# A change to a kernel

A Trainium2 kernel in raw Bass. Each change is traced through the code before it is run; then its result is given, and at the end why.

## The inputs

From the reference program:

~~~python
kernel_name = 'mk_flamingo_gated_d1_seqx_r4_a57a69'
~~~

The reference program's inputs, by name, type and shape:

~~~text
x: float32 [1, 2048, 256]
ctx_1024: float32 [1, 1601, 256]
mask_1x1xSxS2_bk0: bool [1, 1, 2048, 1601]
g_xattn: float32 [1]
g_ffn: float32 [1]
L0_xattn_Wq: float32 [256, 1024]
L0_xattn_Wk: float32 [256, 1024]
L0_xattn_Wv: float32 [256, 1024]
L0_xattn_Wo: float32 [1024, 256]
L0_ffn_Wg: float32 [8, 256]
L0_ffn_W1: float32 [8, 512, 256]
L0_ffn_W2: float32 [8, 512, 256]
L0_ffn_W3: float32 [8, 256, 512]
~~~

## The kernel

This version passes the check below. Parts that the changes do not touch are left out, as marked.

~~~python
from contextlib import ExitStack
import concourse.bass as bass
from concourse import mybir
F32 = mybir.dt.float32
F32R = mybir.dt.float32r
BF16 = mybir.dt.bfloat16
I32 = mybir.dt.int32
U8 = mybir.dt.uint8
ALU = mybir.AluOpType
ACT = mybir.ActivationFunctionType
AX = mybir.AxisListType
P = 128
S = 2048
SK = 1601
D = 256
H = 16
HD = 64
KT = D // P
NT = S // P
PAIR = 2 * P
NI = NT // 2
LOW0 = 32
UNITS = 2 * H
# ... lines 24 to 27 left out
NS = 4
# ... lines 29 to 36 left out
EPS = 1e-5
NE = 8
FH = 512
HT = FH // P
REGION = S + P
NG = 2 * S // P + NE - 1
# ... lines 43 to 48 stand in the diff
    return b * BK, LASTK if last else BK, EVEN if last else BK, STRIP if last else BK // NS
def build(nc, x, ctxT, mask, g_xattn, g_ffn, Wq, Wk, Wv, Wo, WgT, W1T, W2T, W3T, out):
    with ExitStack() as ctx:
        def sb(name, shape, dt, scope=ctx):
            return scope.enter_context(nc.sbuf_tensor(name, shape, dt))
        def psum(name):
            return ctx.enter_context(nc.psum_tensor(name, [P, 512], F32))
        def sem(name):
            return ctx.enter_context(nc.semaphore(name))
        xs = sb("xs", [P, NT, D], F32)
        xnT = sb("xnT", [P, KT, S], F32)
        ident = sb("ident", [P, P], F32)
        ones = sb("ones", [P, P], F32)
        before = sb("before", [P, P], F32)
        stat = sb("stat", [P, 4, NT], F32)
        gates = sb("gates", [P, 2], F32)
        tanh_g = sb("tanh_g", [P, 2], F32)
        halves = sb("halves", [P, NT, 6], F32)
        mean_var = sb("mean_var", [P, NT, 2], F32)
        word_max = sb("word_max", [P, 2, NT], F32)
        rowflag = sb("rowflag", [P, 4], F32)
        plainflag = sb("plainflag", [1, 1], I32)
        wg_sb = sb("wg_sb", [P, KT, NE], F32)
        rank = sb("rank", [P, NE], F32)
        number = sb("number", [P, NE], F32)
# ... lines 74 to 79 stand in the diff
            q_parts = sb("q_parts", [P, H, PAIR], F32R, attn)
            wq_sb = sb("wq_sb", [P, KT, H * HD], F32, attn)
            wo_sb = sb("wo_sb", [P, H // 2, D], F32, attn)
            with ExitStack() as fast:
# ... lines 84 to 95 left out
                probs = sb("probs", [P, 2, LASTP], F32, fast)
                probsT = sb("probsT", [STRIP, 2, NS, 2, PAIR], F32R, fast)
                oT = sb("oT", [P, 4, PAIR], F32, fast)
                neg_max = sb("neg_max", [P, 2], F32, fast)
# ... lines 100 to 105 stand in the diff
                g_ctxT = sb("g_ctxT", [P, KT, SKP], F32, slow)
                g_v = sb("g_v", [STRIP, NB * NS, H, VW], F32, slow)
                g_wv = sb("g_wv", [P, KT, H * HD], F32, slow)
# ... lines 109 to 119 left out
                g_min = sb("g_min", [P, 8], F32, slow)
        with ExitStack() as ffn:
# ... lines 122 to 140 stand in the diff
            sched_s = sb("sched_s", [1, 2, NSCHED], F32, ffn)
# ... lines 142 to 148 stand in the diff
            silu = sb("silu", [P, FH], F32, ffn)
            gated = sb("gated", [P, FH], F32, ffn)
            gatedT = sb("gatedT", [P, HT, P], F32, ffn)
            yg = sb("yg", [P, 2, D], F32, ffn)
        ps_s = [psum("ps_s0"), psum("ps_s1")]
        ps_t = [psum("ps_t0"), psum("ps_t1")]
        ps_o = [psum("ps_o0"), psum("ps_o1")]
        ps_a, ps_b = psum("ps_a"), psum("ps_b")
# ... lines 157 to 160 left out
        const_ready, pads_ready = sem("const_ready"), sem("pads_ready")
# ... lines 162 to 175 left out
        wo_ps, x2_ready = sem("wo_ps"), sem("x2_ready")
        attention_done = sem("attention_done")
        stored = sem("stored")
        carried = sem("carried")
        g_w_in, g_mask_in, g_bias_ready, g_pads = sem("g_w_in"), sem("g_mask_in"), sem("g_bias_ready"), sem("g_pads")
        g_v_ps, g_v_ready, g_staged = sem("g_v_ps"), sem("g_v_ready"), sem("g_staged")
        g_k_ps, g_khi_ready, g_klo_ready = sem("g_k_ps"), sem("g_khi_ready"), sem("g_klo_ready")
        g_scores_ready, g_masked_ready, g_min_ready = sem("g_scores_ready"), sem("g_masked_ready"), sem("g_min_ready")
# ... lines 184 to 195 stand in the diff
        xg_in = [sem(f"xg{n}_in") for n in range(RING)]
        xgT_ps, xgT_ready = sem("xgT_ps"), sem("xgT_ready")
# ... lines 198 to 201 left out
        wg_in = sem("wg_in")
        x_regrouped = nc.dram_tensor("x_regrouped", (NOWHERE + P, XW), F32, kind="Internal").ap()
# ... lines 204 to 209 stand in the diff
            eng.wait_ge(w_in, W_ALL)
            eng.wait_ge(k_lo_ready, H)
            eng.wait_ge(v_lo_ready, 2 * NS)
            eng.wait_ge(biases_ready, NM)
            eng.wait_ge(pads_set, 1)
        def last_block_only(eng):
            eng.wait_ge(flag_ready, 1)
            return eng.value_load(plainflag[0:1, 0:1], min_val=0, max_val=1) == 1
# ... lines 218 to 220 left out
        ENGINES = 5
        CONSTS = 10
        @block.sync
        def _(sp):
# ... lines 225 to 239 left out
            with sp.If(last_block_only(sp)):
# ... lines 241 to 243 left out
                with sp.Fori(1, NI) as i:
                    for half in range(2):
                        sp.wait_ge(masked_ready, UNITS * i - UNITS + H * (half + 1))
                        sp.dma_start(bias_cur[:, half, :, :], biases[:, bass.ds(2 * i, 2), :]).then_inc(bias_in[half], 16)
                sp.nop().then_inc(attention_done, 1)
            with sp.Else():
# ... lines 250 to 253 left out
                with sp.Fori(0, NT) as i:
                    sp.wait_ge(g_bias_ready, i + 1)
# ... lines 256 to 265 stand in the diff
            sp.wait_ge(pads_made, 2)
            sp.dma_start(out[S:, :], pads[:, 0:D]).then_inc(stored, 16)
            sp.dma_start(x_regrouped[NOWHERE:, :], pads[:, :]).then_inc(padded, 16)
            sp.wait_ge(sched_ready, 1)
            for e in range(NE):
                row = sp.value_load(pad_row[0:1, e:e + 1], min_val=0, max_val=(NE - 1) * REGION + S)
                sp.dma_start(x_regrouped[bass.ds(row, P), :], pads[:, :]).then_inc(padded, 16)
            sp.wait_ge(padded, 16 * (NE + 1))
            sp.wait_ge(scattered, 16 * 2 * NT)
# ... lines 275 to 290 left out
        def _(pool):
# ... lines 292 to 295 left out
            pool.memset(ident[:, :], 0.0).then_inc(const_ready, 1)
            pool.wait_ge(const_ready, 1)
# ... lines 298 to 303 stand in the diff
                               pattern=[[1, P]], channel_multiplier=-1).then_inc(const_ready, 1)
            for tile, base, step, n in ((rank, NE, -1, NE), (number, 0, 1, NE), (fill, 0, P, NT), (turn, 0, 1, NSCHED)):
                pool.iota(tile[:, :], pattern=[[step, n]], base=base, channel_multiplier=0,
                          allow_small_or_imprecise_dtypes=True).then_inc(const_ready, 1)
            pool.iota(row_no[:, :], pattern=[[P, NT + 1]], base=0, channel_multiplier=1,
                      allow_small_or_imprecise_dtypes=True).then_inc(const_ready, 1)
            for c in range(NM):
                pool.wait_ge(mask_in[c % 2], 16 * (c // 2 + 1))
                pool.tensor_scalar(biases[:, c * MT:(c + 1) * MT, :], mask8[:, c % 2, :, LAST0:SK], -MASKED, MASKED,
                                   ALU.mult, ALU.add).then_inc(biases_ready, 1)
# ... lines 314 to 316 left out
            with pool.If(last_block_only(pool)):
# ... lines 318 to 327 left out
                pool.nop().then_inc(attention_done, 1)
            with pool.Else():
                settled(pool)
                pool.memset(g_ctxT[:, :, SK:], 0.0).then_inc(g_pads, 1)
                pool.memset(g_v[:, :, :, HD:], 1.0).then_inc(g_pads, 1)
# ... lines 333 to 353 stand in the diff
            pool.wait_ge(stored, 5 * 16)
            def add_tile(i, k):
# ... lines 356 to 360 left out
                if not isinstance(s, int):
                    pool.sem_inc(carried, 1)
                pool.indirect_dma_start(out=out, out_offset=bass.IndirectOffsetOnAxis(ap=ids[:, k % RING:k % RING + 1], axis=0),
                                        in_=yg[:, k % 2, :], in_offset=None, compute_op=ALU.add).then_inc(added, 16)
# ... lines 365 to 372 left out
        def _(act):
# ... lines 374 to 382 left out
            for c in range(0, 8, 2):
                act.wait_ge(xnT_ps, c + 1)
                k, t0 = c % 2, 4 * (c // 2)
                act.copy(xnT[:, k, t0 * P:(t0 + 4) * P], ps_t[0][:, :]).then_inc(xnT_act, 1)
                for half in range(2):
                    act.wait_ge(v_ps, c + half + 1)
                    act.copy(v_parts[:, c // 2, 8 * half:8 * half + 8, 0, :],
                             ps_s[half][0:STRIP, :].rearrange("p (h d) -> p h d", h=8)).then_inc(v_hi_ready, 1)
            act.wait_ge(g_in, 32)
            act.activation(tanh_g[:, :], gates[:, :], ACT.Tanh).then_inc(tanh_ready, 1)
            def q_high_parts(b, batch, odd, bank=ps_a):
                act.wait_ge(q_ps, batch + 1)
# ... lines 395 to 400 stand in the diff
            def fast_attention():
                def exps(i, k):
                    n = UNITS * i + k
# ... lines 404 to 409 left out
                def high_inverses(i, g):
                    act.wait_ge(invT_ps, 4 * i + g + 1)
                    act.copy(invT[0:4, :], ps_b[0:4, 0:PAIR]).then_inc(invT_hi, 1)
# ... lines 413 to 419 left out
                def output_of_low_v(i, h):
# ... lines 421 to 424 left out
                    act.copy(oT[p0:p0 + HD, h // 2 % 4, :], ps_o[h % 2][HD:P, 0:PAIR]).then_inc(o_low, 1)
                def step(i, j, last=False):
                    if not (last and j + 5 >= UNITS):
                        exps(i, j + 5)
                    if j + 4 >= 0 and not (last and j + 4 >= UNITS):
                        high_probs(i, j + 4)
                    if j >= 0 and j % 2 == 1:
                        output_of_low_v(i, j // 2)
                    if j >= 0 and j % 8 == 4:
                        high_inverses(i, j // 8)
                    if j >= 0 and j % 8 == 6 and not last:
# ... lines 436 to 441 stand in the diff
                    step(0, j)
                with act.Fori(1, NI - 1) as i:
                    for j in range(UNITS):
# ... lines 445 to 447 left out
                act.wait_ge(probs_ready, UNITS * NI)
                act.wait_ge(o_low, H * NI)
                act.nop().then_inc(attention_done, 1)
            with act.If(last_block_only(act)):
                fast_attention()
            def full_attention():
                settled(act)
                act.sem_inc(g_probsT_ready, 1)
                for c in range(2 * NB * NS):
                    act.wait_ge(g_v_ps, c + 1)
                    half, w = c % 2, block_of(c // 2 // NS)[3]
                    act.copy(g_v[0:w, c // 2, 8 * half:8 * half + 8, 0:HD],
                             ps_s[half][0:w, :].rearrange("p (h d) -> p h d", h=8)).then_inc(g_v_ready, 1)
                with act.Fori(0, NT) as i:
                    for half in range(2):
                        act.wait_ge(q_ps, 2 * i + half + 5)
                        src = ps_a[:, :].rearrange("p (c n) -> p c n", c=4)
                        act.copy(q_parts[0:HD, 8 * half:8 * half + 8:2, 0:P], src[0:HD]).then_inc(q_hi, 1)
                        act.copy(q_parts[HD:P, 8 * half + 1:8 * half + 8:2, 0:P], src[HD:P]).then_inc(q_hi, 1)
                    with act.Fori(0, H) as h:
# ... lines 468 to 474 left out
                        for b in range(NB):
                            w = block_of(b)[3]
                            act.wait_ge(g_probsT_ps, NB * n + b + 1)
                            act.copy(g_probsT[0:w, :], ps_t[0][0:w, :]).then_inc(g_probsT_ready, 1)
                    for half in range(2):
                        act.wait_ge(g_oT_ps, 2 * i + half + 1)
                        act.copy(g_oT[:, 4 * half:4 * half + 4, :],
                                 [ps_b, ps_a][half][:, :].rearrange("p (c n) -> p c n", c=4)).then_inc(g_oT_ready, 1)
                act.wait_ge(g_oT_ready, 2 * NT)
# ... lines 484 to 501 stand in the diff
                   .then_inc(xgT_ready, 1)
            def silu_of(s):
# ... lines 504 to 506 left out
                act.activation(silu[:, :], ps_s[0][:, :], ACT.Silu).then_inc(silu_ready, 1)
            def copy_gatedT(s):
# ... lines 509 to 511 left out
                act.copy(gatedT[:, :, :], ps_t[0][:, :].rearrange("p (k n) -> p k n", k=HT)).then_inc(gatedT_ready, 1)
# ... lines 513 to 529 left out
        def _(dve):
            def rows(col):
                return stat[:, col, :].unsqueeze(2).to_broadcast([P, NT, D])
# ... lines 533 to 536 left out
            def q_low_parts(b, batch, odd, bank=ps_a):
                dve.wait_ge(q_hi, 2 * batch + odd + 1)
                src = bank[:, :].rearrange("p (c n) -> p c n", c=2)
# ... lines 540 to 574 left out
            for c in range(1, 8, 2):
                dve.wait_ge(xnT_ps, c + 1)
                k, t0 = c % 2, 4 * (c // 2)
                dve.tensor_copy(xnT[:, k, t0 * P:(t0 + 4) * P], ps_t[1][:, :]).then_inc(xnT_dve, 1)
                for half in range(2):
                    dve.wait_ge(v_hi_ready, c + half)
                    v = v_parts[:, c // 2, 8 * half:8 * half + 8, :, :]
                    dve.tensor_tensor(v[:, :, 1, :], ps_s[half][0:STRIP, :].rearrange("p (h d) -> p h d", h=8),
                                      v[:, :, 0, :], ALU.subtract).then_inc(v_lo_ready, 1)
# ... lines 584 to 586 left out
            dve.tensor_reduce(rowflag[:, 0:1], word_max[:, 0, 0:NM], AX.X, ALU.max).then_inc(flag_step, 1)
            dve.tensor_reduce(rowflag[:, 1:2], word_max[:, 1, :], AX.X, ALU.min).then_inc(flag_step, 1)
            dve.wait_ge(flag_step, 2)
            dve.tensor_scalar(rowflag[:, 2:3], rowflag[:, 0:1], 0.0, None, ALU.is_equal).then_inc(flag_step, 1)
# ... lines 591 to 596 stand in the diff
            dve.wait_ge(flag_sum, 1)
            dve.tensor_scalar(plainflag[:, :], ps_o[0][0:1, 0:1], float(P), None, ALU.is_equal)\
               .then_inc(flag_ready, 1)
            def fast_attention():
                def mask_and_max(i, k):
                    n = UNITS * i + k
                    if k % H == 0:
                        dve.wait_ge(bias_in[k % UNITS // H], 16 * (i + k // UNITS) + 16)
# ... lines 605 to 632 left out
                def output(i, h):
# ... lines 634 to 636 left out
                    dve.tensor_tensor(dst, ps_o[h % 2][0:HD, 0:PAIR], dst, ALU.add).then_inc(oT_ready, 1)
                def residual(i, g):
                    dve.wait_ge(wo_ps, 4 * i + g + 1)
                    two = xs[:, bass.ds(2 * i, 2), :]
                    dve.scalar_tensor_tensor(out=two, in0=ps_b[:, :].rearrange("p (t d) -> p t d", t=2),
                                             scalar=tanh_g[:, 0:1], in1=two, op0=ALU.mult, op1=ALU.add)\
                       .then_inc(x2_ready, 1)
# ... lines 644 to 649 stand in the diff
                        low_probs(i, j + 4)
                    if j >= 0 and j % 2 == 1:
                        output(i, j // 2)
                    if j >= 0 and j % 8 == 5:
                        low_inverses(i, j // 8)
                    if j >= 0 and j % 8 == 7:
                        normalise(i, j // 8)
                    if j >= 0 and j % 8 == 6 and not last:
# ... lines 658 to 669 stand in the diff
                with dve.Fori(1, NI - 1) as i:
                    for j in range(UNITS):
                        step(i, j)
                for j in range(UNITS):
# ... lines 674 to 679 stand in the diff
            def full_attention():
                settled(dve)
                for free in (g_klo_ready, g_masked_ready, g_o_ready, g_x2_ready, g_bias_ready):
                    dve.sem_inc(free, 1)
                dve.wait_ge(g_w_in, 48)
                with dve.Fori(0, NT) as i:
# ... lines 686 to 688 left out
                    for half in range(2):
                        dve.wait_ge(q_hi, 4 * i + 2 * half + 10)
                        src = ps_a[:, :].rearrange("p (c n) -> p c n", c=4)
# ... lines 692 to 698 left out
                    with dve.Fori(0, H) as h:
# ... lines 700 to 704 left out
                        for b in range(NB):
                            k0, keys, even, _ = block_of(b)
# ... lines 707 to 716 left out
                        dve.tensor_reduce(g_min[:, 4:5], g_min[:, 0:NB], AX.X, ALU.min).then_inc(g_min_ready, 1)
                        dve.wait_ge(g_pv_block, NB * n + NB + 1)
                        dve.reciprocal(g_min[:, 5:6], ps_o[0][:, HD:VW]).then_inc(g_inv_ready, 1)
                        dve.wait_ge(g_inv_ready, n + 1)
                        dve.tensor_scalar(o_rows[:, bass.ds(h * HD, HD)], ps_o[0][:, 0:HD], g_min[:, 5:6], None,
                                          ALU.mult).then_inc(g_o_ready, 1)
                    dve.wait_ge(g_wo_ps, i + 1)
# ... lines 724 to 798 stand in the diff
            for shift in (1, 2, 4):
                a, b = tiles[:, src, :], tiles[:, src + 1, :] if src < 2 else tiles[:, 0, :]
                step(dve.tensor_copy(b[:, 0:shift], a[:, 0:shift]))
                step(dve.tensor_tensor(b[:, shift:], a[:, shift:], a[:, 0:NE - shift], ALU.add))
                src = (src + 1) % 3
            ends = tiles[0:1, src, :]
            def spread(v):
                return v.unsqueeze(1).to_broadcast([1, NSCHED, NE])
# ... lines 807 to 858 left out
        def _(pe):
# ... lines 860 to 871 left out
            for c in range(8):
                s, half, k, t0 = c // 2, c % 2, c % 2, 4 * (c // 2)
# ... lines 874 to 883 left out
                for k in range(KT):
                    mm = pe.matmul(ps_s[c % 2][0:STRIP, :], ctx_last[:, k, s * STRIP:(s + 1) * STRIP],
                                   wv_sb[:, k, half * 512:(half + 1) * 512], start=(k == 0), stop=(k == KT - 1))
                mm.then_inc(v_ps, 1)
# ... lines 888 to 893 stand in the diff
            pe.wait_ge(xnT_dve, 4)
            for b in range(4):
                if b >= 2:
                    pe.wait_ge(q_split, 2 * b - 2)
                for pair in (2 * b, 2 * b + 1):
                    for k in range(KT):
                        mm = project_q(pair, k, 0, [ps_a, ps_b][b % 2])
# ... lines 901 to 906 stand in the diff
                pe.wait_ge(head_of_set, 5)
                def scores(i, k):
                    n, h, t = UNITS * i + k, k // 2 % H, k % 2
# ... lines 910 to 915 left out
                    pe.matmul(ps_s[t][:, 0:EVEN], q, k_lo[:, h, :], start=False, stop=True).then_inc(scores_ready, 1)
# ... lines 917 to 925 left out
                def probs_v(i, h, part):
                    if part == 0:
                        pe.wait_ge(probsT_lo, UNITS * i + 2 * h + 2)
# ... lines 929 to 936 left out
                    if part == 1:
# ... lines 938 to 943 stand in the diff
                        mm = pe.transpose(ps_b[0:4, t * P:(t + 1) * P], inv_sum[:, t, :], ident[:, :])
# ... lines 945 to 966 left out
                def step(i, j, last=False):
                    if not (last and j + 6 >= UNITS):
                        scores(i, j + 6)
                    if j + 4 >= 0 and not (last and j + 4 >= UNITS):
                        transposes(i, j + 4)
                    if j >= 0 and j % 2 == 0:
# ... lines 973 to 978 stand in the diff
                        spread_inverses(i, j // 8)
                    if j >= 9 and j % 8 == 1:
                        out_projection(i, j // 8 - 1)
                    if j == 1 and not first(i, 1):
                        out_projection(i - 1, 3)
                    if j >= 0 and not last:
                        next_queries(i, j)
# ... lines 986 to 997 left out
            def full_attention():
# ... lines 999 to 1011 left out
                with pe.Fori(0, NT) as i:
# ... lines 1013 to 1023 left out
                    with pe.Fori(0, H) as h:
                        n = H * i + h
                        pe.wait_ge(g_staged, 3 * n + 3)
                        for b in range(NB):
                            k0, keys, even, _ = block_of(b)
# ... lines 1029 to 1040 left out
                        for b in range(NB):
                            k0, _, _, w = block_of(b)
# ... lines 1043 to 1060 left out
                    for p in range(H // 2):
                        mm = pe.matmul(ps_b[:, 0:D], g_oT[:, p, :], wo_sb[:, p, :], start=(p == 0), stop=(p == H // 2 - 1))
                    mm.then_inc(g_wo_ps, 1)
                pe.wait_ge(g_wo_ps, NT)
# ... lines 1065 to 1091 stand in the diff
                if not (isinstance(s, int) and s == 0):
                    pe.wait_ge(xgT_ready, s)
                for c in range(KT):
# ... lines 1095 to 1179 left out
~~~

## The check

Each version is built for the chip and then run in the instruction-level simulator with its race detector on. The run must end, and the outputs must be finite and agree with the reference within bounds. A version can fail by a data race, a semaphore race, a deadlock, NaN or inf, wrong values, a read of memory that it has not written, or a refusal by the build. The simulator fills memory that was never written with NaN and refuses most reads of bytes that still belong to an earlier tile.

## Change 1, to the kernel above

~~~diff
--- before.py
+++ after.py
@@ -43,6 +43,7 @@
 NSCHED = NG
 NOWHERE = NE * REGION
 W_COL, ID_COL, XW = D, D + 1, D + 2
+RSQRT_BITS = float(0x5f3759df)
 RING = 4
 def block_of(b):
     last = b == NB - 1
@@ -74,6 +75,20 @@
         row_no = sb("row_no", [P, NT + 1], F32)
         fill = sb("fill", [P, NT], F32)
         turn = sb("turn", [P, NSCHED], F32)
+        pads = sb("pads", [P, XW], F32)
+        var = sb("var", [P, 3, 2], F32)
+        logits = sb("logits", [P, 2, NE], F32)
+        work = sb("work", [P, 2, 2, NE], F32)
+        won = sb("won", [P, 2, NE], F32)
+        pick = sb("pick", [P, 2], F32)
+        chosen = sb("chosen", [P, 2, 2, NE], F32)
+        both = sb("both", [P, 2, NE], F32)
+        top = sb("top", [P, 2, 2], F32)
+        gap = sb("gap", [P, 3, 2], F32)
+        counts = sb("counts", [P, 2, 2, NE], F32)
+        taken = sb("taken", [P, NE], F32)
+        place_f = sb("place_f", [P, 2, NE], F32)
+        place = sb("place", [P, 2, 2], I32)
         with ExitStack() as attn:
             with ExitStack() as early:
                 wk2_sb = sb("wk2_sb", [P, KT, H, 2, HD], F32, early)
@@ -100,6 +115,8 @@
                 sum_exp = sb("sum_exp", [P, 2, 2, 4], F32, fast)
                 inv_sum = sb("inv_sum", [P, 2, 4], F32, fast)
                 invT = sb("invT", [LOW0 + 4, PAIR], F32R, fast)
+                rows = sb("rows", [P, 2, 2, XW], F32, fast)
+                rowsT = sb("rowsT", [P, 2, KT, P], F32, fast)
                 head_of_f = sb("head_of_f", [LOW0 + 4, 2, 2, HD], F32, fast)
                 head_of = sb("head_of", [LOW0 + 4, 2, 2, HD], F32R, fast)
             with ExitStack() as slow:
@@ -122,19 +139,7 @@
             w1_sb = sb("w1_sb", [P, KT, NE, FH], F32, ffn)
             w2_sb = sb("w2_sb", [P, KT, NE, FH], F32, ffn)
             w3_sb = sb("w3_sb", [P, HT, NE, D], F32, ffn)
-            xn2 = sb("xn2", [P, 2, NT, XW], F32, ffn)
-            sq2 = sb("sq2", [P, NT, D], F32, ffn)
-            chosen = sb("chosen", [P, 2, NT, NE], F32, ffn)
-            logits = sb("logits", [P, NT, NE], F32, ffn)
-            work = sb("work", [P, NT, NE], F32, ffn)
-            both = sb("both", [P, NT, NE], F32, ffn)
-            sums = sb("sums", [P, 2, NT, NE], F32, ffn)
-            place_f = sb("place_f", [P, NT, NE], F32, ffn)
-            top = sb("top", [P, 2, NT], F32, ffn)
-            pick = sb("pick", [P, NT], F32, ffn)
-            weight = sb("weight", [P, 2, NT], F32, ffn)
-            denom = sb("denom", [P, 2, NT], F32, ffn)
-            place = sb("place", [P, 2, NT], I32, ffn)
+            total = sb("total", [P, NE], F32, ffn)
             tiles = sb("tiles", [P, 4, NE], F32, ffn)
             has_tile = sb("has_tile", [P, NE, NT], F32, ffn)
             sched_f = sb("sched_f", [1, 4, NSCHED, NE], F32, ffn)
@@ -142,7 +147,6 @@
             sched = sb("sched", [1, 2, NSCHED], I32, ffn)
             pad_row_f = sb("pad_row_f", [1, NE], F32, ffn)
             pad_row = sb("pad_row", [1, NE], I32, ffn)
-            pads = sb("pads", [P, XW], F32, ffn)
             xg = sb("xg", [P, RING, XW], F32, ffn)
             ids = sb("ids", [P, RING], I32, ffn)
             xgT = sb("xgT", [P, 2, KT, P], F32, ffn)
@@ -184,12 +188,15 @@
         g_probs_ready, g_probsT_ps, g_probsT_ready = sem("g_probs_ready"), sem("g_probsT_ps"), sem("g_probsT_ready")
         g_pv_block, g_inv_ready, g_o_ready = sem("g_pv_block"), sem("g_inv_ready"), sem("g_o_ready")
         g_oT_ps, g_oT_ready, g_wo_ps, g_x2_ready = sem("g_oT_ps"), sem("g_oT_ready"), sem("g_wo_ps"), sem("g_x2_ready")
-        xn2_ready, sq2_ready, std2_ready, ln2 = sem("xn2_ready"), sem("sq2_ready"), sem("std2_ready"), sem("ln2")
-        xn2T_ps, xn2T_act, xn2T_dve = sem("xn2T_ps"), sem("xn2T_act"), sem("xn2T_dve")
-        logits_ps, both_ready, prefix_ps = sem("logits_ps"), sem("both_ready"), sem("prefix_ps")
-        route, exp_gap_ready, diff_ready = sem("route"), sem("exp_gap_ready"), sem("diff_ready")
-        places_ready, weights_set, ids_set = sem("places_ready"), sem("weights_set"), sem("ids_set")
-        sched_ready, pads_made, xn2_twice = sem("sched_ready"), sem("pads_made"), sem("xn2_twice")
+        pair_added, stats_taken = sem("pair_added"), sem("stats_taken")
+        stats_ready, pool_step, rows_ready = sem("stats_ready"), sem("pool_step"), sem("rows_ready")
+        rowsT_ps, rowsT_ready = sem("rowsT_ps"), sem("rowsT_ready")
+        logits_ps, logits_ready = sem("logits_ps"), sem("logits_ready")
+        gap_ready, exp_gap_ready, denom_ready, weigher_ready = (
+            sem("gap_ready"), sem("exp_gap_ready"), sem("denom_ready"), sem("weigher_ready"))
+        both_ready, counts_ps, counts_ready = sem("both_ready"), sem("counts_ps"), sem("counts_ready")
+        chosen_step, routed, route = sem("chosen_step"), sem("routed"), sem("route")
+        sched_ready, pads_made = sem("sched_ready"), sem("pads_made")
         scattered, padded = sem("scattered"), sem("padded")
         expert_in = [sem(f"expert{e}_in") for e in range(NE)]
         experts_ready = sem("experts_ready")
@@ -204,6 +211,10 @@
         block = ctx.enter_context(nc.Block())
         def first(n, count):
             return isinstance(n, int) and n < count
+        def load_expert(eng, e):
+            eng.dma_start(w1_sb[:, :, e, :], W1T[e].rearrange("(k p) n -> p k n", p=P)).then_inc(expert_in[e], 16)
+            eng.dma_start(w2_sb[:, :, e, :], W2T[e].rearrange("(k p) n -> p k n", p=P)).then_inc(expert_in[e], 16)
+            eng.dma_start(w3_sb[:, :, e, :], W3T[e].rearrange("(k p) n -> p k n", p=P)).then_inc(expert_in[e], 16)
         def table(eng, row, s, top_value):
             return eng.value_load(sched[0:1, row, bass.ds(s, 1)], min_val=0, max_val=top_value)
         def settled(eng):
@@ -256,10 +267,8 @@
                     sp.dma_start(g_mask8[:, :], mask[bass.ts(i, P), :]).then_inc(g_mask_in, 16)
                 sp.nop().then_inc(attention_done, 1)
             sp.wait_ge(attention_done, ENGINES)
-            for e in range(NE):
-                sp.dma_start(w1_sb[:, :, e, :], W1T[e].rearrange("(k p) n -> p k n", p=P)).then_inc(expert_in[e], 16)
-                sp.dma_start(w2_sb[:, :, e, :], W2T[e].rearrange("(k p) n -> p k n", p=P)).then_inc(expert_in[e], 16)
-                sp.dma_start(w3_sb[:, :, e, :], W3T[e].rearrange("(k p) n -> p k n", p=P)).then_inc(expert_in[e], 16)
+            for e in range(2):
+                load_expert(sp, e)
             for c in range(4):
                 sp.dma_start(out[c * 4 * P:(c + 1) * 4 * P, :].rearrange("(t p) d -> p t d", p=P),
                              xs[:, 4 * c:4 * c + 4, :]).then_inc(stored, 16)
@@ -298,6 +307,7 @@
             pool.affine_select(out=ident[:, :], in_=ident[:, :], compare_op=ALU.not_equal, fill=1.0, base=0,
                                pattern=[[-1, P]], channel_multiplier=1).then_inc(const_ready, 1)
             pool.memset(ones[:, :], 1.0).then_inc(const_ready, 1)
+            pool.memset(pads[:, :], 0.0).then_inc(pads_made, 1)
             pool.memset(before[:, :], 1.0).then_inc(const_ready, 1)
             pool.wait_ge(const_ready, 4)
             pool.affine_select(out=before[:, :], in_=before[:, :], compare_op=ALU.is_gt, fill=0.0, base=0,
@@ -333,21 +343,61 @@
                 pool.memset(g_probs[:, SK:], 0.0).then_inc(g_pads, 1)
                 pool.wait_ge(g_pads, 3)
                 pool.nop().then_inc(attention_done, 1)
-            pool.wait_ge(attention_done, ENGINES)
-            pool.memset(pads[:, :], 0.0).then_inc(pads_made, 1)
             pool.wait_ge(pads_made, 1)
+            pool.wait_ge(const_ready, CONSTS)
             pool.tensor_copy(pads[:, ID_COL:], row_no[:, NT:]).then_inc(pads_made, 1)
-            for c in range(2):
-                pool.tensor_copy(xn2[:, c, :, ID_COL:], row_no[:, 0:NT].unsqueeze(2)).then_inc(ids_set, 1)
-            pool.wait_ge(ids_set, 2)
-            pool.wait_ge(weights_set, 2)
-            pool.wait_ge(xn2_ready, 1)
-            pool.wait_ge(xn2_twice, 1)
-            pool.wait_ge(places_ready, 1)
-            for t in range(NT):
+            pool.tensor_scalar(taken[:, :], number[:, :], float(REGION), None, ALU.mult).then_inc(pads_made, 1)
+            pool.wait_ge(pads_made, 3)
+            STEPS = 31
+            with pool.Fori(0, NI) as i:
+                taken_steps = [0]
+                def step(ins):
+                    taken_steps[0] += 1
+                    ins.then_inc(pool_step, 1)
+                    ready(pool_step, STEPS * i + taken_steps[0])
+                def ready(semaphore, value):
+                    pool.wait_ge(semaphore, value)
+                    pool.sem_inc(carried, 1)
+                def per_tile(v):
+                    return v.unsqueeze(1).to_broadcast([P, 2, NE])
+                ready(stats_ready, i + 1)
+                half, inv, t = (var[:, n, :] for n in range(3))
+                step(pool.tensor_scalar(t, mean_var[:, 0:2, 1], EPS, None, ALU.add))
+                step(pool.tensor_scalar(half, t, -0.5, None, ALU.mult))
+                step(pool.tensor_scalar(inv.bitcast(I32), t.bitcast(I32), -0.5, RSQRT_BITS, ALU.mult, ALU.add))
+                for _ in range(4):
+                    step(pool.tensor_tensor(t, inv, inv, ALU.mult))
+                    step(pool.tensor_tensor(t, t, half, ALU.mult))
+                    step(pool.scalar_tensor_tensor(out=inv, in0=t, scalar=1.5, in1=inv, op0=ALU.add, op1=ALU.mult))
+                step(pool.tensor_tensor(rows[:, 0, :, 0:D], xs[:, bass.ds(2 * i, 2), :],
+                                        mean_var[:, 0:2, 0].unsqueeze(2).to_broadcast([P, 2, D]), ALU.subtract))
+                pool.tensor_tensor(rows[:, 0, :, 0:D], rows[:, 0, :, 0:D], inv.unsqueeze(2).to_broadcast([P, 2, D]),
+                                   ALU.mult).then_inc(rows_ready, 1)
+                ready(rows_ready, i + 1)
+                step(pool.tensor_copy(rows[:, 1, :, 0:D], rows[:, 0, :, 0:D]))
                 for c in range(2):
-                    pool.indirect_dma_start(out=x_regrouped, out_offset=bass.IndirectOffsetOnAxis(ap=place[:, c, t:t + 1], axis=0),
-                                            in_=xn2[:, c, t, :], in_offset=None).then_inc(scattered, 16)
+                    step(pool.tensor_copy(rows[:, c, :, ID_COL:], row_no[:, bass.ds(2 * i, 2)].unsqueeze(2)))
+                ready(weigher_ready, i + 1)
+                step(pool.tensor_scalar(rows[:, 0, :, W_COL], gap[:, 2, :], tanh_g[:, 1:2], None, ALU.mult))
+                step(pool.tensor_tensor(rows[:, 1, :, W_COL], rows[:, 0, :, W_COL], gap[:, 1, :], ALU.mult))
+                ready(counts_ready, i + 1)
+                step(pool.tensor_tensor(place_f[:, :, :], counts[:, 0, :, :], per_tile(taken[:, :]), ALU.add))
+                step(pool.tensor_tensor(place_f[:, 1, :], place_f[:, 1, :], counts[:, 1, 0, :], ALU.add))
+                for c in range(2):
+                    step(pool.tensor_tensor(work[:, c, :, :], place_f[:, :, :], chosen[:, c, :, :], ALU.mult))
+                for width in (4, 2, 1):
+                    step(pool.tensor_tensor(work[..., 0:width], work[..., 0:width], work[..., width:2 * width], ALU.add))
+                step(pool.tensor_copy(place[:, :, :], work[:, :, :, 0]))
+                for t in range(2):
+                    step(pool.tensor_tensor(taken[:, :], taken[:, :], counts[:, 1, t, :], ALU.add))
+                assert taken_steps[0] == STEPS
+                for t in range(2):
+                    for c in range(2):
+                        pool.indirect_dma_start(out=x_regrouped,
+                                                out_offset=bass.IndirectOffsetOnAxis(ap=place[:, c, t:t + 1], axis=0),
+                                                in_=rows[:, c, t, :], in_offset=None).then_inc(scattered, 16)
+                pool.wait_ge(scattered, 64 * i + 64)
+                pool.sem_inc(routed, 1)
             for e in range(NE):
                 pool.wait_ge(expert_in[e], 48)
                 pool.nop().then_inc(experts_ready, 1)
@@ -395,6 +445,20 @@
                 src = bank[:, :].rearrange("p (c n) -> p c n", c=2)
                 p0 = odd * HD
                 act.copy(q_parts[p0:p0 + HD, 4 * b + odd:4 * b + 4:2, :], src[p0:p0 + HD]).then_inc(q_hi, 1)
+            def routing(i, j):
+                if j == 11:
+                    act.wait_ge(rowsT_ps, i + 1)
+                    act.copy(rowsT[:, :, :, :], ps_b[:, :].rearrange("p (t k n) -> p t k n", t=2, k=KT)).then_inc(rowsT_ready, 1)
+                if j == 19:
+                    act.wait_ge(logits_ps, i + 1)
+                    act.copy(logits[:, :, :], ps_b[:, 0:2 * NE].rearrange("p (t e) -> p t e", t=2)).then_inc(logits_ready, 1)
+                if j == 26:
+                    act.wait_ge(gap_ready, i + 1)
+                    act.activation(gap[:, 1, :], gap[:, 0, :], ACT.Exp).then_inc(exp_gap_ready, 1)
+                if j == 27:
+                    act.wait_ge(counts_ps, i + 1)
+                    act.copy(counts[:, :, :, :], ps_b[:, 0:4 * NE].rearrange("p (c t e) -> p c t e", c=2, t=2))\
+                       .then_inc(counts_ready, 1)
             for b in range(4):
                 for odd in range(2):
                     q_high_parts(b, b, odd, [ps_a, ps_b][b % 2])
@@ -436,6 +500,8 @@
                         q_high_parts(j // 8, 4 * i + 4 + j // 8, 0)
                     if j >= 8 and j % 8 == 0 and not last:
                         q_high_parts(j // 8 - 1, 4 * i + 3 + j // 8, 1)
+                    if j >= 0 and not first(i, 1):
+                        routing(i - 1, j)
                     if j == 0 and not first(i, 1):
                         q_high_parts(3, 4 * i + 3, 1)
                 for j in range(-5, UNITS):
@@ -484,18 +550,16 @@
                 act.nop().then_inc(attention_done, 1)
             with act.Else():
                 full_attention()
+            with act.If(last_block_only(act)):
+                for j in range(UNITS):
+                    routing(NI - 1, j)
+            with act.Else():
+                with act.Fori(0, NI) as i:
+                    for j in range(UNITS):
+                        routing(i, j)
             act.wait_ge(attention_done, ENGINES)
-            act.wait_ge(ln2, 3)
-            act.activation(sq2[:, :, :], xn2[:, 0, :, 0:D], ACT.Square).then_inc(sq2_ready, 1)
-            act.wait_ge(ln2, 5)
-            act.activation(stat[:, 2, :], stat[:, 1, :], ACT.Sqrt).then_inc(std2_ready, 1)
-            for c in range(0, 8, 2):
-                act.wait_ge(xn2T_ps, c + 1)
-                k, t0 = c // 4, 4 * (c % 4)
-                act.copy(xnT[:, k, t0 * P:(t0 + 4) * P], ps_s[0][:, :]).then_inc(xn2T_act, 1)
-            act.copy(xn2[:, 1, :, 0:D], xn2[:, 0, :, 0:D]).then_inc(xn2_twice, 1)
-            act.wait_ge(diff_ready, 1)
-            act.activation(denom[:, 0, :], pick[:, :], ACT.Exp).then_inc(exp_gap_ready, 1)
+            for e in range(2, NE):
+                load_expert(act, e)
             def copy_xgT(s, buf):
                 act.wait_ge(xgT_ps, s + 1)
                 act.copy(xgT[:, buf, :, :], ps_t[1][:, 0:KT * P].rearrange("p (k n) -> p k n", k=KT))\
@@ -591,6 +655,57 @@
             dve.tensor_scalar(rowflag[:, 3:4], rowflag[:, 1:2], 0.0, None, ALU.is_gt).then_inc(flag_step, 1)
             dve.wait_ge(flag_step, 4)
             dve.tensor_tensor(rowflag[:, 0:1], rowflag[:, 2:3], rowflag[:, 3:4], ALU.mult).then_inc(flag_step, 1)
+            def choose_experts(i, n):
+                def spread(v):
+                    return v.unsqueeze(2).to_broadcast([P, 2, NE])
+                ranks = rank[:, :].unsqueeze(1).to_broadcast([P, 2, NE])
+                c, n_c = n // 6, n % 6
+                if n == 0:
+                    dve.wait_ge(logits_ready, i + 1)
+                else:
+                    dve.wait_ge(chosen_step, 11 * i + n)
+                if n_c == 0:
+                    ins = dve.tensor_reduce(top[:, c, :], logits[:, :, :], AX.X, ALU.max)
+                if n_c == 1:
+                    ins = dve.tensor_tensor(won[:, :, :], logits[:, :, :], spread(top[:, c, :]), ALU.is_equal)
+                if n_c == 2:
+                    ins = dve.tensor_tensor(won[:, :, :], won[:, :, :], ranks, ALU.mult)
+                if n_c == 3:
+                    ins = dve.tensor_reduce(pick[:, :], won[:, :, :], AX.X, ALU.max)
+                if n_c == 4:
+                    ins = dve.tensor_tensor(chosen[:, c, :, :], ranks, spread(pick[:, :]), ALU.is_equal)
+                if n_c == 5:
+                    ins = dve.scalar_tensor_tensor(out=logits[:, :, :], in0=chosen[:, 0, :, :], scalar=-3e38,
+                                                   in1=logits[:, :, :], op0=ALU.mult, op1=ALU.add)
+                ins.then_inc(chosen_step, 1)
+            def early_routing(i, j):
+                if 20 <= j < 26:
+                    choose_experts(i, 2 * (j - 20))
+            def routing(i, j):
+                if j == 3:
+                    dve.wait_ge(pair_added, i + 1)
+                    if not first(i, 1):
+                        dve.wait_ge(rows_ready, i)
+                    dve.sem_inc(carried, 1)
+                    for t in range(2):
+                        dve.bn_stats(halves[:, t, :], xs[:, bass.ds(2 * i + t, 1), :].squeeze(1)).then_inc(stats_taken, 1)
+                if j == 4:
+                    dve.wait_ge(stats_taken, 2 * i + 2)
+                    for t in range(2):
+                        ins = dve.bn_aggr(mean_var[:, t, :], halves[:, t, :])
+                    ins.then_inc(stats_ready, 1)
+                if 20 <= j < 25:
+                    choose_experts(i, 2 * (j - 20) + 1)
+                if j == 26:
+                    dve.wait_ge(chosen_step, 11 * i + 11)
+                    dve.tensor_tensor(both[:, :, :], chosen[:, 0, :, :], chosen[:, 1, :, :], ALU.add).then_inc(both_ready, 1)
+                    dve.tensor_tensor(gap[:, 0, :], top[:, 1, :], top[:, 0, :], ALU.subtract).then_inc(gap_ready, 1)
+                if j == 27:
+                    dve.wait_ge(exp_gap_ready, i + 1)
+                    dve.tensor_scalar(gap[:, 2, :], gap[:, 1, :], 1.0, None, ALU.add).then_inc(denom_ready, 1)
+                if j == 28:
+                    dve.wait_ge(denom_ready, i + 1)
+                    dve.reciprocal(gap[:, 2, :], gap[:, 2, :]).then_inc(weigher_ready, 1)
             for b in range(4):
                 for odd in range(2):
                     q_low_parts(b, b, odd, [ps_a, ps_b][b % 2])
@@ -644,6 +759,8 @@
                 def step(i, j, last=False):
                     if not (last and j + 6 >= UNITS):
                         mask_and_max(i, j + 6)
+                    if j >= 0 and not first(i, 1):
+                        early_routing(i - 1, j)
                     if j >= 0 and j % 8 == 3:
                         inverses(i, j // 8)
                     if j + 4 >= 0 and not (last and j + 4 >= UNITS):
@@ -658,12 +775,16 @@
                         q_low_parts(j // 8, 4 * i + 4 + j // 8, 0)
                     if j >= 8 and j % 8 == 0 and not last:
                         q_low_parts(j // 8 - 1, 4 * i + 3 + j // 8, 1)
+                    if j >= 0 and not first(i, 1):
+                        routing(i - 1, j)
                     if j == 0 and not first(i, 1):
                         q_low_parts(3, 4 * i + 3, 1)
                     if j >= 10 and j % 8 == 2:
                         residual(i, j // 8 - 1)
                     if j == 2 and not first(i, 1):
                         residual(i - 1, 3)
+                        dve.wait_ge(x2_ready, 4 * i)
+                        dve.sem_inc(pair_added, 1)
                 dve.wait_ge(tanh_ready, 1)
                 for j in range(-6, UNITS):
                     step(0, j)
@@ -674,6 +795,7 @@
                     step(NI - 1, j, last=True)
                 residual(NI - 1, 3)
                 dve.wait_ge(x2_ready, 4 * NI)
+                dve.sem_inc(pair_added, 1)
                 dve.nop().then_inc(attention_done, 1)
             with dve.If(last_block_only(dve)):
                 fast_attention()
@@ -724,75 +846,29 @@
                     dve.scalar_tensor_tensor(out=xs[:, i, :], in0=ps_b[:, 0:D], scalar=tanh_g[:, 0:1],
                                              in1=xs[:, i, :], op0=ALU.mult, op1=ALU.add).then_inc(g_x2_ready, 1)
                 dve.wait_ge(g_x2_ready, NT + 1)
+                dve.sem_inc(pair_added, NI)
                 dve.nop().then_inc(attention_done, 1)
             with dve.Else():
                 full_attention()
+            with dve.If(last_block_only(dve)):
+                for j in range(UNITS):
+                    early_routing(NI - 1, j)
+                    routing(NI - 1, j)
+            with dve.Else():
+                with dve.Fori(0, NI) as i:
+                    for j in range(UNITS):
+                        early_routing(i, j)
+                        routing(i, j)
             dve.wait_ge(attention_done, ENGINES)
-            dve.tensor_reduce(stat[:, 0, :], xs[:, :, :], AX.X, ALU.add).then_inc(ln2, 1)
-            dve.wait_ge(ln2, 1)
-            dve.tensor_scalar(stat[:, 0, :], stat[:, 0, :], 1.0 / D, None, ALU.mult).then_inc(ln2, 1)
-            dve.wait_ge(ln2, 2)
-            dve.tensor_tensor(xn2[:, 0, :, 0:D], xs[:, :, :], rows(0), ALU.subtract).then_inc(ln2, 1)
-            dve.wait_ge(sq2_ready, 1)
-            dve.tensor_reduce(stat[:, 1, :], sq2[:, :, :], AX.X, ALU.add).then_inc(ln2, 1)
-            dve.wait_ge(ln2, 4)
-            dve.tensor_scalar(stat[:, 1, :], stat[:, 1, :], 1.0 / D, EPS, ALU.mult, ALU.add).then_inc(ln2, 1)
-            dve.wait_ge(std2_ready, 1)
-            dve.reciprocal(stat[:, 3, :], stat[:, 2, :]).then_inc(ln2, 1)
-            dve.wait_ge(ln2, 6)
-            dve.tensor_tensor(xn2[:, 0, :, 0:D], xn2[:, 0, :, 0:D], rows(3), ALU.mult).then_inc(xn2_ready, 1)
-            for c in range(1, 8, 2):
-                dve.wait_ge(xn2T_ps, c + 1)
-                k, t0 = c // 4, 4 * (c % 4)
-                dve.tensor_copy(xnT[:, k, t0 * P:(t0 + 4) * P], ps_s[1][:, :]).then_inc(xn2T_dve, 1)
-            routed = [0]
+            steps = [0]
             def step(ins):
-                routed[0] += 1
+                steps[0] += 1
                 ins.then_inc(route, 1)
-                dve.wait_ge(route, routed[0])
-            def per_expert(v):
-                return v.unsqueeze(2).to_broadcast([P, NT, NE])
-            def per_tile(v):
-                return v.unsqueeze(1).to_broadcast([P, NT, NE])
-            dve.wait_ge(logits_ps, 1)
-            step(dve.tensor_copy(logits[:, :, :], ps_o[1][:, 0:NT * NE].rearrange("p (t e) -> p t e", e=NE)))
-            for c in range(2):
-                step(dve.tensor_reduce(top[:, c, :], logits[:, :, :], AX.X, ALU.max))
-                step(dve.tensor_tensor(work[:, :, :], logits[:, :, :], per_expert(top[:, c, :]), ALU.is_equal))
-                step(dve.tensor_tensor(work[:, :, :], work[:, :, :], per_tile(rank[:, :]), ALU.mult))
-                step(dve.tensor_reduce(pick[:, :], work[:, :, :], AX.X, ALU.max))
-                step(dve.tensor_tensor(chosen[:, c, :, :], per_tile(rank[:, :]), per_expert(pick[:, :]), ALU.is_equal))
-                if c == 0:
-                    step(dve.scalar_tensor_tensor(out=logits[:, :, :], in0=chosen[:, 0, :, :], scalar=-3e38,
-                                                  in1=logits[:, :, :], op0=ALU.mult, op1=ALU.add))
-            dve.tensor_tensor(both[:, :, :], chosen[:, 0, :, :], chosen[:, 1, :, :], ALU.add).then_inc(both_ready, 1)
-            dve.tensor_tensor(pick[:, :], top[:, 1, :], top[:, 0, :], ALU.subtract).then_inc(diff_ready, 1)
-            dve.wait_ge(exp_gap_ready, 1)
-            step(dve.tensor_scalar(denom[:, 1, :], denom[:, 0, :], 1.0, None, ALU.add))
-            step(dve.reciprocal(denom[:, 1, :], denom[:, 1, :]))
-            step(dve.tensor_scalar(weight[:, 0, :], denom[:, 1, :], tanh_g[:, 1:2], None, ALU.mult))
-            step(dve.tensor_tensor(weight[:, 1, :], weight[:, 0, :], denom[:, 0, :], ALU.mult))
-            for c in range(2):
-                dve.tensor_copy(xn2[:, c, :, W_COL:W_COL + 1], weight[:, c, :].unsqueeze(2)).then_inc(weights_set, 1)
-            dve.wait_ge(prefix_ps, 1)
-            step(dve.tensor_copy(sums[:, 0, :, :], ps_b[:, 0:NT * NE].rearrange("p (t e) -> p t e", e=NE)))
-            src = 0
-            for shift in (1, 2, 4, 8):
-                a, b = sums[:, src, :, :], sums[:, 1 - src, :, :]
-                step(dve.tensor_copy(b[:, 0:shift, :], a[:, 0:shift, :]))
-                step(dve.tensor_tensor(b[:, shift:, :], a[:, shift:, :], a[:, 0:NT - shift, :], ALU.add))
-                src = 1 - src
-            upto = sums[:, src, :, :]
-            in_tile = ps_a[:, 0:NT * NE].rearrange("p (t e) -> p t e", e=NE)
+                dve.wait_ge(route, steps[0])
+            dve.wait_ge(routed, NI)
             step(dve.tensor_scalar(tiles[:, 3, :], number[:, :], float(REGION), None, ALU.mult))
-            step(dve.tensor_tensor(place_f[:, :, :], in_tile, per_tile(tiles[:, 3, :]), ALU.add))
-            step(dve.tensor_tensor(place_f[:, 1:, :], place_f[:, 1:, :], upto[:, 0:NT - 1, :], ALU.add))
-            for c in range(2):
-                step(dve.tensor_tensor(work[:, :, :], place_f[:, :, :], chosen[:, c, :, :], ALU.mult))
-                step(dve.tensor_reduce(top[:, c, :], work[:, :, :], AX.X, ALU.add))
-            dve.tensor_copy(place[:, :, :], top[:, :, :]).then_inc(places_ready, 1)
-            total = upto[:, NT - 1, :]
-            step(dve.tensor_tensor(has_tile[:, :, :], total.unsqueeze(2).to_broadcast([P, NE, NT]),
+            step(dve.tensor_tensor(total[:, :], taken[:, :], tiles[:, 3, :], ALU.subtract))
+            step(dve.tensor_tensor(has_tile[:, :, :], total[:, :].unsqueeze(2).to_broadcast([P, NE, NT]),
                                    fill[:, :].unsqueeze(1).to_broadcast([P, NE, NT]), ALU.is_gt))
             step(dve.tensor_reduce(tiles[:, 0, :], has_tile[:, :, :], AX.X, ALU.add))
             src = 0
@@ -888,6 +964,7 @@
             def project_q(pair, k, i, bank=ps_a):
                 return pe.matmul(bank[:, pair % 2 * PAIR:(pair % 2 + 1) * PAIR], wq_sb[:, k, pair * P:(pair + 1) * P],
                                  xnT[:, k, bass.ts(i, PAIR)], start=(k == 0), stop=(k == KT - 1))
+            pe.wait_ge(wg_in, 16)
             pe.wait_ge(w_in, W_ALL)
             pe.wait_ge(k_lo_ready, H)
             pe.wait_ge(xnT_act, 4)
@@ -901,6 +978,27 @@
                 mm.then_inc(q_ps, 1)
             pe.wait_ge(flag_step, 5)
             pe.matmul(ps_o[0][0:1, 0:1], ones[:, 0:1], rowflag[:, 0:1], start=True, stop=True).then_inc(flag_sum, 1)
+            def routing(i, j):
+                if j == 11:
+                    pe.wait_ge(rows_ready, i + 1)
+                    for t in range(2):
+                        for k in range(KT):
+                            mm = pe.transpose(ps_b[:, (KT * t + k) * P:(KT * t + k + 1) * P],
+                                              rows[:, 0, t, k * P:(k + 1) * P], ident[:, :])
+                    mm.then_inc(rowsT_ps, 1)
+                if j == 19:
+                    pe.wait_ge(rowsT_ready, i + 1)
+                    for t in range(2):
+                        for k in range(KT):
+                            mm = pe.matmul(ps_b[:, t * NE:(t + 1) * NE], rowsT[:, t, k, :], wg_sb[:, k, :],
+                                           start=(k == 0), stop=(k == KT - 1))
+                    mm.then_inc(logits_ps, 1)
+                if j == 27:
+                    pe.wait_ge(both_ready, i + 1)
+                    pe.wait_ge(logits_ready, i + 1)
+                    flat = both[:, :, :].rearrange("p t e -> p (t e)")
+                    pe.matmul(ps_b[:, 0:2 * NE], before[:, :], flat, start=True, stop=True)
+                    pe.matmul(ps_b[:, 2 * NE:4 * NE], ones[:, :], flat, start=True, stop=True).then_inc(counts_ps, 1)
             def fast_attention():
                 pe.wait_ge(v_lo_ready, 2 * NS)
                 pe.wait_ge(pads_set, 1)
@@ -938,6 +1036,8 @@
                         mm.then_inc(pv_ready, 1)
                 def transpose_inverses(i, g):
                     pe.wait_ge(inv_ready, 4 * i + g + 1)
+                    if g > 0 and not first(i, 1):
+                        pe.wait_ge([None, rowsT_ready, logits_ready, counts_ready][g], i)
                     if not first(4 * i + g, 1):
                         pe.wait_ge(x2_ready, 4 * i + g)
                     for t in range(2):
@@ -973,6 +1073,9 @@
                         probs_v(i, j // 2, 1)
                     if j >= -1 and j % 2 == 1 and not (last and j == UNITS - 1):
                         probs_v(i, (j + 1) // 2, 0)
+                    if j in (11, 19, 27) and not first(i, 1):
+                        pe.wait_ge(x2_ready, 4 * i + j // 8)
+                        routing(i - 1, j)
                     if j >= 0 and j % 8 == 4:
                         transpose_inverses(i, j // 8)
                     if j >= 0 and j % 8 == 6:
@@ -1065,27 +1168,14 @@
                 pe.nop().then_inc(attention_done, 1)
             with pe.Else():
                 full_attention()
+            with pe.If(last_block_only(pe)):
+                for j in range(UNITS):
+                    routing(NI - 1, j)
+            with pe.Else():
+                with pe.Fori(0, NI) as i:
+                    for j in range(UNITS):
+                        routing(i, j)
             pe.wait_ge(attention_done, ENGINES)
-            pe.wait_ge(xn2_ready, 1)
-            for c in range(8):
-                k, t0 = c // 4, 4 * (c % 4)
-                if c >= 2:
-                    pe.wait_ge([xn2T_act, xn2T_dve][c % 2], c // 2)
-                for t in range(4):
-                    mm = pe.transpose(ps_s[c % 2][:, t * P:(t + 1) * P], xn2[:, 0, t0 + t, k * P:(k + 1) * P], ident[:, :])
-                mm.then_inc(xn2T_ps, 1)
-            pe.wait_ge(xn2T_act, 4)
-            pe.wait_ge(xn2T_dve, 4)
-            pe.wait_ge(wg_in, 16)
-            for t in range(NT):
-                for k in range(KT):
-                    mm = pe.matmul(ps_o[1][:, t * NE:(t + 1) * NE], xnT[:, k, t * P:(t + 1) * P], wg_sb[:, k, :],
-                                   start=(k == 0), stop=(k == KT - 1))
-            mm.then_inc(logits_ps, 1)
-            pe.wait_ge(both_ready, 1)
-            flat = both[:, :, :].rearrange("p t e -> p (t e)")
-            pe.matmul(ps_a[:, 0:NT * NE], before[:, :], flat, start=True, stop=True)
-            pe.matmul(ps_b[:, 0:NT * NE], ones[:, :], flat, start=True, stop=True).then_inc(prefix_ps, 1)
             def transpose_x(i, k):
                 s = RING * i + k
                 pe.wait_ge(xg_in[k % RING], 16 * (i + k // RING + 1))
~~~

### Trace

1. Hunks in order.
 - RSQRT_BITS is new.
 - Persistent tiles `pads`, `var`, `logits`, `work`, `taken`, `place` and others are new.
 - `rows` and `rowsT` join the `fast` scope.
 - The large routing tiles leave `ffn`, and `total` enters.
 - Semaphores are swapped.
 - SP loads experts 0-1 and ACT loads 2-7.
 - The `pads` memset moves earlier.
 - Pool gets a per-pair loop: rsqrt, rows, places, scatter.
 - ACT, DVE and PE get `routing(i, j)` inside the attention steps, with tails after them.
 - `transpose_inverses` gains waits on ps_b.
 - `pair_added` is incremented.
 - The whole-tensor LN2, logits and prefix code goes, with its waits.

2. Pool count. 3 for t/half/inv, 12 Newton, 1 subtract, 1 copy, 2 id copies, 2 weights, 2 place_f, 2 work, 3 folds, 1 place, 2 taken = 31. `STEPS = 31` holds. The rows multiply uses `rows_ready` instead, waited by `ready(rows_ready, i + 1)`.

3. Rsqrt arithmetic. `inv` bits = -0.5*bits(t) + 0x5f3759df, computed in fp32. The rounding costs low mantissa bits only, and the result fits int32. Each round forms t = inv², t = t*(-0.5v), inv = (t+1.5)*inv, which is Newton. Four rounds reach fp32. `half` is taken before t is overwritten. All operands are in SBUF, legal for Pool.

4. Pair schedule in the fast path. DVE at step i, j=2 does `residual(i - 1, 3)`, waits x2_ready 4i, and increments pair_added to i. At j=3 `routing(i-1)` waits pair_added i. Pair 0 is routed at i=1, pair 5 at i=6, pair 6 at i=7, and pair 7 in the tail after `sem_inc(pair_added, 1)` makes 8. The slow path adds NI = 8 at once, after g_x2_ready. All eight pairs are covered once.

5. Is ps_b free when routing takes it? At i=3, j=11 PE waits x2_ready 13, which is residual(3,0) at DVE step 10. At j=19 it waits 14 and at j=27 it waits 15. Then `transpose_inverses` g=1,2,3 (j=12,20,28) waits rowsT_ready, logits_ready, counts_ready at 3, the values pair 2 produces. So ACT's copy is finished before PE overwrites the bank. In the tail, rows_ready 8 follows pair_added 8, which follows x2_ready 32. No bank conflict remains.

6. Could these waits form a cycle? PE step 11 needs DVE step 10. That needs scores(16) from PE step 10, high_probs(14) from ACT step 10, and out_projection from PE step 9. ACT step 11 needs PE step 11. DVE step 20 needs logits_ready from ACT 19, from PE 19, from DVE 18. PE 27 needs both_ready from DVE 26; ACT 26 needs gap_ready from DVE 26, whose low_probs(30) needs high_probs(30), issued in ACT 26 before its routing. DVE 27 needs ACT 26. rows_ready comes from Pool after DVE step 4, and for it Pool waits for nothing later of the same pair. No cycle in the printed lines.

7. Expert choice. n = 0..10 with `11 * i + n`; even n at j=20..25 in early_routing, odd n at j=20..24 after it. n=5 masks logits, n=6..10 repeat for c=1. The order is 0,1,...,10, and j=26 waits 11i+11. Consistent.

8. Reuse across pairs. ACT rewrites `logits` for pair i+1 only after logits_ps, from rowsT_ready, from rows_ready i+2, which Pool issues after counts_ready i+1, hence after `both` was read and the choice was done. `chosen`, `gap` and `counts` are read by Pool steps awaited before the next rows_ready. `mean_var` is rewritten after `wait_ge(rows_ready, i)`. `rows` is rewritten after `wait_ge(scattered, 64 * i + 64)`, the full count of four DMAs; the Trainium skill's DMA page says only the full count means landed, and here it is full.

9. Constants. DVE reads `rank` before attention_done. The logits chain goes through rows_ready, and Pool waited `const_ready, CONSTS` (10) before its loop: 5 for ident/ones/before, 4 iotas, row_no. `before` and `ones` on PE close through the same chain. `tanh_g` is read after weigher_ready, which follows ACT's Exp, queued behind its Tanh.

10. SP waits pads_made 2 while `taken` adds a third increment. Can a wrong pair meet it? The increments are from one Pool queue in order, and that queue is strict FIFO. Besides, SP's wait comes late. Closed by attention_done and stored work before it only in time, by queue order in principle.

11. Overlap of `rows` with expert weights, since tail routing follows attention_done. Weights fill 3 × 32 KiB = 96 KiB from the scope base. Before `rows` in attn/fast: q_parts 16, wq 8, wo 8, v_parts about 32 (17-partition strips, 4*16*2*64*4), probsT 16, oT 4: 84 KiB. k_hi and k_lo add about 50 and biases about 12, with bias_cur more, since every name outside the scopes is printed and these are not among them. That gives at least 146 KiB, above 96, assuming stacked allocation; some declarations are left out. So DMAs of experts do not meet `rows` or `rowsT`. The ffn tiles beyond 96 KiB (`total`, `tiles`, `sched_f`, `xg`) are written after `dve.wait_ge(routed, NI)` or after sched_ready/scattered.

12. Slow path. Even if `rows` aliased slow tiles, Pool writes after stats_ready, after DVE's g_x2_ready NT+1, which follows PE and ACT of the last row tile.

13. Places. `taken` starts at e*REGION. counts[:,0] is the exclusive prefix inside a tile, counts[:,1] the tile totals; tile 1 adds total of tile 0, then both totals join `taken`. The fold over 8 experts uses widths 4,2,1. `total = taken - base`. Both `start=True` matmuls into ps_b are whole groups on disjoint columns, so clearing bits loses no data. Scatter finishes before pad rows through routed, then sched_ready.

14. Names. `def rows(col)` in the DVE block shadows the tile only there, and DVE does not touch that tile. `wg_in` is now waited before attention; its DMA issue is left out. Growth is about 6 KiB in the fast scope; its total cannot be formed. Semaphores go from 18 removed to 19 added.

15. Weighing. No fault was found. The riskiest access is the tail write and scatter read of `rows` while experts load over the attention scope, closed by the 96 KiB extent below `rows` and by `dve.wait_ge(routed, NI)`. Left open are hidden allocations and space. The forecast is a pass.

Verdict before the run: it passes the check (chance of passing: 77 in 100).

### Result

The version was refused by the build.

~~~text
ValueError: I-591: Engine Pool is invalid for TensorScalarPtr instruction. Must be DVE. A scalar_tensor_tensor runs only on the Vector engine (DVE), and the compiler refuses the program. Use nc.vector.scalar_tensor_tensor
  line 1267, in kernel: build(nc, *args)
  line 299, in build: @block.gpsimd
  line 371, in _: step(pool.scalar_tensor_tensor(out=inv, in0=t, scalar=1.5, in1=inv, op0=ALU.add, op1=ALU.mult))
~~~

## Trying a fix

The build stops with I-591: `scalar_tensor_tensor` runs only on DVE, but the line named at 371, `step(pool.scalar_tensor_tensor(out=inv, in0=t, scalar=1.5, in1=inv, op0=ALU.add, op1=ALU.mult))`, puts it on Pool. Change 1 adds that line inside `for _ in range(4):`. That all its operands lie in SBUF does not help, since the engine itself is refused. The repair must form (t + 1.5) * inv from instructions that Pool accepts: a `tensor_scalar` add into `t`, then a `tensor_tensor` multiply into `inv`, each awaited. Each round then has four steps instead of three, so 31 + 4 = 35, and `STEPS` must follow for both the waits and the assertion. Moving the round to DVE would need new handshakes. The other printed `scalar_tensor_tensor` calls are already on `dve`.

~~~diff
--- before.py
+++ after.py
@@ -349,5 +349,5 @@
             pool.tensor_scalar(taken[:, :], number[:, :], float(REGION), None, ALU.mult).then_inc(pads_made, 1)
             pool.wait_ge(pads_made, 3)
-            STEPS = 31
+            STEPS = 35
             with pool.Fori(0, NI) as i:
                 taken_steps = [0]
@@ -369,5 +369,6 @@
                     step(pool.tensor_tensor(t, inv, inv, ALU.mult))
                     step(pool.tensor_tensor(t, t, half, ALU.mult))
-                    step(pool.scalar_tensor_tensor(out=inv, in0=t, scalar=1.5, in1=inv, op0=ALU.add, op1=ALU.mult))
+                    step(pool.tensor_scalar(t, t, 1.5, None, ALU.add))
+                    step(pool.tensor_tensor(inv, t, inv, ALU.mult))
                 step(pool.tensor_tensor(rows[:, 0, :, 0:D], xs[:, bass.ds(2 * i, 2), :],
                                         mean_var[:, 0:2, 0].unsqueeze(2).to_broadcast([P, 2, D]), ALU.subtract))
~~~

Both replacements use forms that Pool already runs in this loop ahead of the refused line, and the values are the same. The step total is 35, so the assertion and each `pool_step` wait agree, and no space is added. The refusal may have hidden a later one: `tensor_scalar` with the per-partition scalar `tanh_g[:, 1:2]` on Pool, or a race fault in the many new tiles. Those weigh against an otherwise likely pass. Chance of passing: 73 in 100.

The patched version passed the check.

The pass confirms that Pool takes the add and the multiply in place of the fused form, and that a count of 35 agrees with the waits; the patched version was not run on a chip. The patch cures the fault for the check and keeps all four Newton rounds. It gives up only the fusion, one more awaited step a round. The feared refusal of `tensor_scalar` with `tanh_g[:, 1:2]` on Pool did not come. No other printed place needs the same mend.

## Why change 1 failed

The deciding rule comes from the message: an instruction kind has to be one that its engine accepts, and this one belongs to the Vector engine, whatever its operands, addresses and order. Before the change the second normalisation was computed by DVE and ACT, with a `Sqrt` on ACT and a `reciprocal` on DVE, and no printed line put the fused form on Pool.

On a chip. The build refuses this version, so no program exists and nothing reaches a chip.

The trace in hindsight. Step 3 went wrong. It read the Newton line and closed with "All operands are in SBUF, legal for Pool". That tests the memory rule only; whether Pool accepts the instruction itself was assumed. The other new Pool arithmetic in the loop is `tensor_scalar`, `tensor_tensor` and `tensor_copy`, so this form stood out.

Step 10 holds by queue order, but its remark on time does not. In the fast path its "only in time" is false: DVE signals `attention_done` only after it has waited for pair 0's `logits_ready`, which rests on `rows_ready`, and Pool gives that after `pool.wait_ge(pads_made, 3)`. In the full path no routing stands before `attention_done`, and Pool signals it before the `tensor_copy` into `pads`, so it does not cover that copy. There queue order closes it: the increments are from one Pool queue in order. So the increment on `taken` cannot meet SP's `wait_ge(pads_made, 2)` in place of the copy's in the full path. The patched version keeps those lines and passes the check, which does not prove them safe on a chip.

Step 14 miscounts the semaphores: the printed lines remove 19 and add 21. Step 11's "17-partition strips" has no printed source. Step 15's "No fault was found" and its forecast of a pass carry the error of step 3 forward. The step count of 31 in step 2 is right for the version as traced.

To carry over. When arithmetic is newly placed on Pool, check each instruction kind against what that engine accepts, apart from the memory of its operands; a `scalar_tensor_tensor` must be on the Vector engine.
